# A change to a kernel

A Trainium2 kernel in raw Bass. Each change is traced through the code before it is run; then its result is given, and at the end why.

## The inputs

From the reference program:

~~~python
kernel_name = 'mk_adaln_d1_jaxref_r8_98c7db'
~~~

The reference program's inputs, by name, type and shape:

~~~text
L0_attn_x: float32 [4, 512, 128]
L0_attn_w_q: float32 [128, 128]
L0_attn_w_k: float32 [128, 128]
L0_attn_w_v: float32 [128, 128]
L0_attn_g_q: float32 [8]
L0_attn_g_k: float32 [8]
L0_attn_w_o: float32 [128, 128]
L0_attn_b_o: float32 [128]
L0_attn_gamma: float32 [128]
L0_attn_beta: float32 [128]
L0_ffn_Ws: float32 [128, 8]
L0_ffn_bs: float32 [8]
L0_ffn_Wg: float32 [8, 128, 344]
L0_ffn_Wu: float32 [8, 128, 344]
L0_ffn_Wd: float32 [8, 344, 128]
L0_c: float32 [4, 128]
L0_wmod: float32 [128, 768]
~~~

## The kernel

This version passes the check below. Parts that the changes do not touch are left out, as marked.

~~~python
from contextlib import ExitStack
import concourse.bass as bass
from concourse import mybir
ALU = mybir.AluOpType
ACT = mybir.ActivationFunctionType
AX_X = mybir.AxisListType.X
F32 = mybir.dt.float32
F32R = mybir.dt.float32r
I32 = mybir.dt.int32
U32 = mybir.dt.uint32
P = 128
HEADS = 16
QUADS = 4
LANES = 4
THRESHOLD = 0.27
SHARPNESS = 15.0
LN_EPS = 1e-5
NORM_EPS = 1e-12
RSQRT_MAGIC = 0x5F3759DF
def adaln_block(nc, x, w_q, w_k, w_v, g_q, g_k, w_o, b_o, gamma, beta, Ws, bs, Wg, Wu, Wd, c, wmod, out):
    B, T, D = x.shape
    HD = D // HEADS
    TT = T // P
    E, _, F = Wg.shape
    FC = -(-F // P)
    FLAST = F - (FC - 1) * P
    NT = B * TT
    STEPS = QUADS * TT
    assert D == P and HD == 8 and T == TT * P and LANES * QUADS == HEADS and TT == 4
    ctx = ExitStack()
    with ctx:
        def sb(name, shape, dt=F32):
            return ctx.enter_context(nc.sbuf_tensor(name, shape, dt))
        def sem(name):
            return ctx.enter_context(nc.semaphore(name))
# ... lines 36 to 38 left out
        sg = tanh[:, 2, :, 0:F]
        hid = tanh[:, 3, :, 0:FC * P]
        ident = sb("ident", [P, P])
# ... lines 42 to 56 left out
        mod = sb("mod", [P, B, 6, D])
        mtmp = sb("mtmp", [P, 2, D])
        gab = sb("gab", [P, B, D])
        wgh = sb("wgh", [P, E, F], F32R)
        wgl = sb("wgl", [P, E, F], F32R)
        wuh = sb("wuh", [P, E, F], F32R)
        wul = sb("wul", [P, E, F], F32R)
        wdh = sb("wdh", [P, E, FC, D], F32R)
        wdl = sb("wdl", [P, E, FC, D], F32R)
        wraw = sb("wraw", [P, 2, FC * D])
        iota8 = sb("iota8", [P, E])
        xin = sb("xin", [P, B, TT, D])
        x1 = xin
        h2T = sb("h2T", [P, TT, D])
        h2h = sb("h2h", [P, NT, P], F32R)
        h2l = sb("h2l", [P, NT, P], F32R)
        lg = sb("lg", [P, NT, E])
        st = sb("st", [P, TT, 6])
        mv = sb("mv", [P, TT, 2])
        ve = sb("ve", [P, TT])
        rstd = sb("rstd", [P, TT])
# ... lines 78 to 82 left out
        sq = sb("sq", [P, 2, TT, D])
# ... lines 84 to 87 left out
        ex = sb("ex", [P, 2, TT, HEADS, 2, 2, HD])
# ... lines 89 to 93 left out
        gvz = sb("gvz", [P, TT, QUADS, LANES, 32])
        QA = sb("QA", [P, QUADS, TT * P], F32R)
        KA = sb("KA", [P, QUADS, TT * P], F32R)
        GQT = sb("GQT", [P, TT * P])
# ... lines 98 to 102 left out
        ve2 = sb("ve2", [P, TT])
        rstd2 = sb("rstd2", [P, TT])
        h2 = sb("h2", [P, TT, D])
        topi = sb("topi", [P, NT, 8], U32)
        free = sq[:].rearrange("p a t d -> p (a t d)")
        top = free[:, 0:NT * 8].rearrange("p (t k) -> p t k", k=8)
        topf = free[:, NT * 8:NT * 16].rearrange("p (t k) -> p t k", k=8)
        wts = free[:, NT * 16:NT * 24].rearrange("p (t k) -> p t k", k=8)
        oh = free[:, NT * 24:NT * 40].rearrange("p (a t k) -> p a t k", a=2, k=8)
        w12 = free[:, NT * 40:NT * 42].rearrange("p (a t) -> p a t", a=2)
        dl = free[:, NT * 42:NT * 43]
        th = free[:, NT * 43:NT * 44]
        ytmp = sb("ytmp", [P, D])
        hTh = QA[:, 0:2, 0:FC * P].rearrange("p a (k q) -> p a k q", k=FC)
        hTl = KA[:, 0:2, 0:FC * P].rearrange("p a (k q) -> p a k q", k=FC)
        S = ctx.enter_context(nc.psum_tensor("S", [P, 2, 2, 512], F32))
        AV = ctx.enter_context(nc.psum_tensor("AV", [P, 512], F32))
        R = ctx.enter_context(nc.psum_tensor("R", [P, 3, 512], F32))
        s_c, s_wm, s_wqkv, s_small, s_bo = sem("s_c"), sem("s_wm"), sem("s_wqkv"), sem("s_small"), sem("s_bo")
# ... lines 122 to 124 left out
        out_stored = sem("out_stored")
# ... lines 126 to 152 left out
        ring_full = sem("ring_full")
        ring_free = sem("ring_free")
        operand_ready = sem("operand_ready")
        scores_ready = sem("scores_ready")
        tanh_ready = sem("tanh_ready")
# ... lines 158 to 161 left out
        rstd2_ready = sem("rstd2_ready")
        xh2_ready = sem("xh2_ready")
        h2_ready = sem("h2_ready")
        h2l_ready = sem("h2l_ready")
        split_ready = sem("split_ready")
        wsplit = sem("wsplit")
        wlo = sem("wlo")
        dl_ready = sem("dl_ready")
        th_ready = sem("th_ready")
        gu_ready = sem("gu_ready")
        silu_ready = sem("silu_ready")
        hid_ready = sem("hid_ready")
        hidT_ps = sem("hidT_ps")
        hTh_ready = sem("hTh_ready")
        hTl_ready = sem("hTl_ready")
        down_done = sem("down_done")
        y_ready = sem("y_ready")
        yo_ready = sem("yo_ready")
        xs = x.rearrange("b (p t) d -> p b t d", t=TT)
        outs = out.rearrange("b (p t) d -> p b t d", t=TT)
        NW = 2 * E
        def copies(a, u):
# ... lines 184 to 186 left out
        USE = {}
        order = []
        def use(*key):
            USE[key] = len(order)
            order.append(key)
# ... lines 192 to 226 left out
        def _(sp):
            sp.dma_start(wm[:], wmod).then_inc(s_wm, 16)
            sp.dma_start(xin[:, 0], xs[:, 0]).then_inc(s_x[0], 16)
            sp.dma_start(wqk[:, 0], w_q).then_inc(s_wqkv, 16)
            sp.dma_start(wqk[:, 1], w_k).then_inc(s_wqkv, 16)
            sp.dma_start(wv[:], w_v).then_inc(s_wqkv, 16)
            for lane in range(LANES):
                src = w_o.rearrange("(i j d) n -> j i d n", i=QUADS, j=LANES)[lane]
                for i in range(QUADS):
                    r0 = 32 * lane + HD * i
                    sp.dma_start(wo[r0:r0 + HD, :], src[i]).then_inc(s_wo, 16)
            for b in range(1, B):
                sp.dma_start(xin[:, b], xs[:, b]).then_inc(s_x[b], 16)
            sp.dma_start(bo[:], b_o.partition_broadcast(P)).then_inc(s_bo, 16)
            sp.wait_ge(consts_ready, 1)
            for n in range(3 * E):
                if n >= 2:
                    sp.wait_ge(wlo, n - 1)
                if n < NW:
                    W = Wg if n < E else Wu
                    sp.dma_start(wraw[:, n % 2, 0:F], W[n % E]).then_inc(s_raw[n % 2], 16)
                else:
                    e = n - NW
                    sp.dma_start(wraw[:, n % 2, 0:(FC - 1) * D],
                                 Wd[e, 0:(FC - 1) * P].rearrange("(k p) d -> p k d", p=P)).then_inc(s_raw[n % 2], 16)
                    sp.dma_start(wraw[0:FLAST, n % 2, (FC - 1) * D:FC * D],
                                 Wd[e, (FC - 1) * P:F]).then_inc(s_raw[n % 2], 16)
            for t in range(NT):
                sp.wait_ge(yo_ready, t + 1)
                sp.dma_start(outs[:, t // TT, t % TT], x1[:, t // TT, t % TT]).then_inc(out_stored, 16)
            sp.wait_ge(out_stored, 16 * NT)
        @block.gpsimd
        def _(pool):
            g = nc.gpsimd
            chain = [0]
            def link(ins):
                chain[0] += 1
                ins.then_inc(pool_chain, 1)
                pool.wait_ge(pool_chain, chain[0])
            link(g.memset(ident[:], 0.0))
            g.affine_select(out=ident[:], in_=ident[:], compare_op=ALU.not_equal, fill=1.0, base=0,
                            pattern=[[-1, P]], channel_multiplier=1).then_inc(ident_ready, 1)
            g.memset(mhalf[:], -0.5)
            g.memset(gvz[:], 0.0)
            g.memset(wraw[:], 0.0)
            g.memset(tanh_bias[:], -THRESHOLD * SHARPNESS)
            g.memset(ones[:], 1.0)
            g.iota(iota8[:], [[1, E]], base=0, channel_multiplier=0,
                   allow_small_or_imprecise_dtypes=True).then_inc(consts_ready, 1)
            pool.wait_ge(s_wqkv, 48)
            g.tensor_copy(wvp[:].rearrange("p (j i d) -> p i j d", j=LANES, i=QUADS),
                          wv[:].rearrange("p (i j d) -> p i j d", i=QUADS, j=LANES)).then_inc(wvp_ready, 1)
            def power(dst, src, ready, n):
                pool.wait_ge(ready, n)
                return g.tensor_tensor(dst, src, mhalf[:], ALU.pow)
            def weights(n):
                pool.wait_ge(wsplit, n + 1)
                if n < NW:
                    hi, lo = ((wgh, wgl), (wuh, wul))[n // E]
                    e = n % E
                    g.tensor_tensor(lo[:, e], wraw[:, n % 2, 0:F], hi[:, e].bitcast(F32),
                                    ALU.subtract).then_inc(wlo, 1)
                else:
                    e = n - NW
                    g.tensor_tensor(wdl[:, e].rearrange("p k d -> p (k d)"), wraw[:, n % 2],
                                    wdh[:, e].rearrange("p k d -> p (k d)").bitcast(F32),
                                    ALU.subtract).then_inc(wlo, 1)
# ... lines 294 to 343 left out
            def residual(b):
                if b >= 1:
                    pool.wait_ge(var2_ready, b)
                g.tensor_tensor(xb[:], xin[:, b], gab[:, b].unsqueeze(1).to_broadcast([P, TT, D]),
                                ALU.add).then_inc(xb_ready, 1)
            def modulate(b):
                pool.wait_ge(xh2_ready, b + 1)
                link(g.tensor_tensor(h2[:], h2[:], mod[:, b, 4].unsqueeze(1).to_broadcast([P, TT, D]), ALU.mult))
                g.tensor_tensor(h2[:], h2[:], mod[:, b, 3].unsqueeze(1).to_broadcast([P, TT, D]),
                                ALU.add).then_inc(h2_ready, 1)
            def h2_lo(b):
                pool.wait_ge(split_ready, b + 1)
                g.tensor_tensor(h2l[:, TT * b:TT * (b + 1)], h2T[:],
                                h2h[:, TT * b:TT * (b + 1)].bitcast(F32), ALU.subtract).then_inc(h2l_ready, 1)
            def norm2(b):
                power(rstd2[:], ve2[:], var2_ready, b + 1).then_inc(rstd2_ready, 1)
            pool.wait_ge(mod_ready, 1)
            pool.wait_ge(s_bo, 16)
            for b in range(B):
                g.tensor_tensor(gab[:, b], mod[:, b, 2], bo[:], ALU.mult).then_inc(gab_ready, 1)
            pool.wait_ge(s_small, 16 * 6)
            pool.wait_ge(gab_ready, B)
            norms(0)
            squares(0)
# ... lines 368 to 374 left out
            for b in range(B):
# ... lines 376 to 388 left out
                for _ in range(3 * E // B):
                    weights(n)
                    n += 1
                if b >= 1:
                    h2_lo(b - 1)
                if more:
                    gated(b + 1)
                    for i in range(QUADS - 1):
# ... lines 397 to 401 left out
            residual(B - 1)
            norm2(B - 1)
            modulate(B - 1)
            h2_lo(B - 1)
        @block.scalar
        def _(act):
            a = nc.scalar
            with nc.allow_non_contiguous_dma(reason="small transposed and column loads"):
                act.dma_start(cT[:], c.rearrange("b d -> d b")).then_inc(s_c, 16)
                act.dma_start(gam[:], gamma.rearrange("(d a) -> d a", a=1)).then_inc(s_small, 16)
                act.dma_start(bet[:], beta.rearrange("(d a) -> d a", a=1)).then_inc(s_small, 16)
            act.dma_start(gqk[:, 0], g_q.partition_broadcast(P)).then_inc(s_small, 16)
            act.dma_start(gqk[:, 1], g_k.partition_broadcast(P)).then_inc(s_small, 16)
            act.dma_start(ws[:], Ws).then_inc(s_small, 16)
            act.dma_start(bsb[:], bs.partition_broadcast(P)).then_inc(s_small, 16)
            act.wait_ge(s_c, 16)
            a.activation(siluc[:], cT[:], ACT.Silu).then_inc(silu_c_ready, 1)
            def gates(b):
                act.wait_ge(dots_ready, b + 1)
                if b >= 1:
                    act.wait_ge(gate_ready, b)
                a.activation(gt[:], dots[:], ACT.Tanh, scale=0.5).then_inc(gt_ready, 1)
            gates(0)
            act.wait_ge(consts_ready, 1)
            for b in range(B):
                for s in range(STEPS):
                    for pr in range(2):
                        n = 2 * (STEPS * b + s) + pr
                        act.wait_ge(scores_ready, n + 1)
                        if n >= 4:
                            act.wait_ge(av_done, (n - 4) // 2 + 1)
                        a.activation(tanh[:, n % 4], S[:, pr], ACT.Tanh, bias=tanh_bias[:, 0:1],
                                     scale=SHARPNESS).then_inc(tanh_ready, 1)
                    if s == 11 and b + 1 < B:
                        gates(b + 1)
            act.wait_ge(dl_ready, 1)
            a.activation(th, dl, ACT.Tanh, scale=0.5).then_inc(th_ready, 1)
            for n in range(NT * E):
                act.wait_ge(gu_ready, n + 1)
                if n >= 2:
                    act.wait_ge(hid_ready, n - 1)
                a.activation(sg[:, n % 2], S[:, n % 2, 0, 0:F], ACT.Silu).then_inc(silu_ready, 1)
        @block.vector
        def _(dve):
            v = nc.vector
            chain = [0]
            def link(ins):
                chain[0] += 1
                ins.then_inc(dve_chain, 1)
                dve.wait_ge(dve_chain, chain[0])
            def full(*key):
                dve.wait_ge(ring_full, USE[key] + 1)
                return R[:, USE[key] % 3]
            dve.wait_ge(silu_c_ready, 1)
# ... lines 456 to 482 left out
            def normalize(dst, src, mv, rstd, ready, n):
                dve.wait_ge(ready, n)
                for tt in range(TT):
                    last = v.tensor_scalar(dst[:, tt], src[:, tt], mv[:, tt, 0:1], rstd[:, tt:tt + 1],
                                           ALU.subtract, ALU.mult)
                return last
# ... lines 489 to 563 left out
            def fuse(b):
# ... lines 565 to 567 left out
                dve.wait_ge(ring_free, USE[("csum", b)] + 1)
                v.scalar_tensor_tensor(fT[:], AV[:], Cs[:, 0:1], GQT[:], ALU.add, ALU.mult).then_inc(fused_ready, 1)
            def post_x1(b):
                r = full("wo", b)
                dve.wait_ge(xb_ready, b + 1)
                v.tensor_tensor(x1[:, b], r[:].rearrange("p (t d) -> p t d", t=TT),
                                mod[:, b, 2].unsqueeze(1).to_broadcast([P, TT, D]), ALU.mult).then_inc(ring_free, 1)
                dve.wait_ge(ring_free, USE[("wo", b)] + 1)
                link(v.tensor_tensor(x1[:, b], x1[:, b], xb[:], ALU.add))
                stats(x1[:, b], st2, mv2, ve2, var2_ready)
            def post_norm(b):
                if b >= 1:
                    dve.wait_ge(ring_full, USE[("h2T", b - 1)] + 1)
                normalize(h2, x1[:, b], mv2, rstd2, rstd2_ready, b + 1).then_inc(xh2_ready, 1)
            def post_h2(b):
                r = full("h2T", b)
                if b >= 1:
                    dve.wait_ge(h2l_ready, b)
                v.tensor_copy(h2T[:].rearrange("p t d -> p (t d)"), r[:]).then_inc(ring_free, 1)
                dve.wait_ge(ring_free, USE[("h2T", b)] + 1)
                v.tensor_copy(h2h[:, TT * b:TT * (b + 1)], h2T[:]).then_inc(split_ready, 1)
                r = full("logit", b)
                v.tensor_tensor(lg[:, TT * b:TT * (b + 1)], r[:, 0:TT * E].rearrange("p (t e) -> p t e", e=E),
                                bsb[:].unsqueeze(1).to_broadcast([P, TT, E]), ALU.add).then_inc(ring_free, 1)
            def weights(n):
                dve.wait_ge(s_raw[n % 2], raw_count(n))
                if n < NW:
                    hi = (wgh, wuh)[n // E]
                    v.tensor_copy(hi[:, n % E], wraw[:, n % 2, 0:F]).then_inc(wsplit, 1)
                else:
                    v.tensor_copy(wdh[:, n - NW].rearrange("p k d -> p (k d)"), wraw[:, n % 2]).then_inc(wsplit, 1)
            def raw_count(n):
                return 16 * sum(1 if m < NW else 2 for m in range(n % 2, n + 1, 2))
# ... lines 601 to 643 left out
            post_norm(B - 1)
            post_h2(B - 1)
            dve.wait_ge(ring_free, len(order))
            for t in range(NT):
                last = v.max(top[:, t], lg[:, t])
            link(last)
            for t in range(NT):
                last = v.max_index(topi[:, t], top[:, t], lg[:, t])
            link(last)
            v.tensor_tensor(dl, top[:, :, 0], top[:, :, 1], ALU.subtract).then_inc(dl_ready, 1)
            link(v.tensor_copy(topf, topi[:]))
            dve.wait_ge(th_ready, 1)
            v.tensor_scalar(w12[:, 0], th, 0.5, 0.5, ALU.mult, ALU.add)
            link(v.tensor_scalar(w12[:, 1], th, -0.5, 0.5, ALU.mult, ALU.add))
            for k in range(2):
                link(v.tensor_tensor(oh[:, k], iota8[:].unsqueeze(1).to_broadcast([P, NT, E]),
                                     topf[:, :, k:k + 1].to_broadcast([P, NT, E]), ALU.is_equal))
                link(v.tensor_tensor(oh[:, k], oh[:, k], w12[:, k].unsqueeze(2).to_broadcast([P, NT, E]), ALU.mult))
            link(v.tensor_tensor(wts, oh[:, 0], oh[:, 1], ALU.add))
            def finish(t):
                dve.wait_ge(down_done, E * (t + 1))
                y = R[:, t % 2, 0:D]
                x1t = x1[:, t // TT, t % TT]
                link(v.tensor_tensor(ytmp[:], y, mod[:, t // TT, 5], ALU.mult))
                v.tensor_tensor(x1t, ytmp[:], x1t, ALU.add).then_inc(yo_ready, 1)
            link(v.memset(hid[:, :, F:FC * P], 0.0))
            N = NT * E
            for n in range(N + 1):
                if n < N:
                    t, e = n // E, n % E
                    dve.wait_ge(silu_ready, n + 1)
                    if n >= 2:
                        dve.wait_ge(hidT_ps, n - 1)
                    v.scalar_tensor_tensor(hid[:, n % 2, 0:F], sg[:, n % 2], wts[:, t, e:e + 1], S[:, n % 2, 1, 0:F],
                                           ALU.mult, ALU.mult).then_inc(hid_ready, 1)
                if n >= 1:
                    m = n - 1
                    dve.wait_ge(hidT_ps, m + 1)
                    if m >= 2:
                        dve.wait_ge(down_done, m - 1)
                    ps = (AV, R[:, 2])[m % 2]
                    v.tensor_copy(hTh[:, m % 2].rearrange("p k d -> p (k d)"), ps[:, 0:FC * P]).then_inc(hTh_ready, 1)
                    dve.wait_ge(hTh_ready, m + 1)
                    v.tensor_tensor(hTl[:, m % 2].rearrange("p k d -> p (k d)"), ps[:, 0:FC * P],
                                    hTh[:, m % 2].rearrange("p k d -> p (k d)").bitcast(F32),
                                    ALU.subtract).then_inc(hTl_ready, 1)
                    if m % E == 2 and m >= E:
                        finish(m // E - 1)
            finish(NT - 1)
        @block.tensor
        def _(pe):
            mm = nc.tensor.matmul
            def claim(*key):
                n = USE[key]
                if n >= 3:
                    pe.wait_ge(ring_free, n - 2)
                return R[:, n % 3]
            pe.wait_ge(silu_b_ready, 1)
            pe.wait_ge(s_wm, 16)
            for b in range(B):
                for half in range(2):
# ... lines 705 to 746 left out
            def values(b, s):
                i, kt = s // TT, s % TT
                if s == 0 and b >= 1:
                    pe.wait_ge(fused_ready, b)
                if kt == 0:
                    pe.wait_ge(gvz_ready, QUADS * b + i + 1)
                for lane in range(LANES):
                    n = 2 * (STEPS * b + s) + lane // 2
                    pe.wait_ge(tanh_ready, n + 1)
                    last = mm(AV[32 * lane:32 * lane + 32, :], gvz[:, kt, i, lane], tanh[:, n % 4, lane % 2],
                              start=s == 0, stop=s == STEPS - 1)
                last.then_inc(av_done, 1)
            def post(b, part):
                if part == 0:
                    pe.wait_ge(fused_ready, b + 1)
                    r = claim("wo", b)
                    for tt in range(TT):
                        last = mm(r[:, tt * P:(tt + 1) * P], fT[:, tt * P:(tt + 1) * P], wo[:], start=True, stop=True)
                    last.then_inc(ring_full, 1)
                elif part == 1:
                    pe.wait_ge(h2_ready, b + 1)
                    transposes(("h2T", b), lambda tt: h2[:, tt])
                else:
                    r = claim("logit", b)
                    pe.wait_ge(ring_free, USE[("h2T", b)] + 1)
                    for tt in range(TT):
                        last = mm(r[:, tt * E:(tt + 1) * E], h2T[:, tt], ws[:], start=True, stop=True)
                    last.then_inc(ring_full, 1)
# ... lines 775 to 782 left out
            for b in range(B):
                more = b + 1 < B
                for s in range(STEPS):
# ... lines 786 to 797 left out
                    if b >= 1 and s in (5, 8, 9):
                        pe.wait_ge(s_wo, 16 * HEADS)
                        post(b - 1, (5, 8, 9).index(s))
                    if more and s in (12, 13, 14):
# ... lines 802 to 804 left out
            values(B - 1, STEPS - 1)
            for part in range(3):
                post(B - 1, part)
            pe.wait_ge(h2l_ready, B)
            pe.wait_ge(tanh_ready, 2 * B * STEPS)
            pe.wait_ge(ring_free, len(order))
            pe.wait_ge(wlo, 3 * E)
            def up(n):
                t, e = n // E, n % E
                if n >= 2:
                    pe.wait_ge(hid_ready, n - 1)
                G, U = S[:, n % 2, 0, 0:F], S[:, n % 2, 1, 0:F]
                mm(G, h2h[:, t], wgh[:, e], start=True, stop=False)
                mm(G, h2h[:, t], wgl[:, e], start=False, stop=False)
                mm(U, h2h[:, t], wuh[:, e], start=True, stop=False)
                mm(U, h2h[:, t], wul[:, e], start=False, stop=False)
                mm(G, h2l[:, t], wgh[:, e], start=False, stop=True)
                mm(U, h2l[:, t], wuh[:, e], start=False, stop=True).then_inc(gu_ready, 1)
            def turn(n):
                pe.wait_ge(hid_ready, n + 1)
                if n >= 2:
                    pe.wait_ge(hTl_ready, n - 1)
                ps = (AV, R[:, 2])[n % 2]
                for k in range(FC):
                    last = nc.tensor.transpose(ps[:, k * P:(k + 1) * P], hid[:, n % 2, k * P:(k + 1) * P], ident[:])
                last.then_inc(hidT_ps, 1)
            def down(n):
                t, e = n // E, n % E
                pe.wait_ge(hTl_ready, n + 1)
                if e == 0 and t >= 2:
                    pe.wait_ge(yo_ready, t - 1)
                y = R[:, t % 2, 0:D]
                for k in range(FC):
                    rows = P if k < FC - 1 else FLAST
                    hi, lo = hTh[0:rows, n % 2, k], hTl[0:rows, n % 2, k]
                    mm(y, hi, wdh[0:rows, e, k], start=e == 0 and k == 0, stop=False)
                    mm(y, hi, wdl[0:rows, e, k], start=False, stop=False)
                    last = mm(y, lo, wdh[0:rows, e, k], start=False, stop=e == E - 1 and k == FC - 1)
                last.then_inc(down_done, 1)
            N = NT * E
            for n in range(N + 2):
                if n < N:
                    up(n)
                if 1 <= n <= N:
                    turn(n - 1)
                if n >= 2:
                    down(n - 2)
_INS = ["x", "w_q", "w_k", "w_v", "g_q", "g_k", "w_o", "b_o", "gamma", "beta"]
_FFN = ["Ws", "bs", "Wg", "Wu", "Wd"]
def kernel(**inputs):
    import numpy as np
    import concourse.bacc as bacc
    from concourse.bass_utils import run_bass_kernel_spmd
    nc = bacc.Bacc("TRN2", target_bir_lowering=False, num_devices=1)
    names = ["L0_attn_" + n for n in _INS] + ["L0_ffn_" + n for n in _FFN] + ["L0_c", "L0_wmod"]
    arrays, args = {}, []
    for name in names:
        a = np.ascontiguousarray(inputs[name])
        arrays[f"in_{name}"] = a
        args.append(nc.dram_tensor(f"in_{name}", a.shape, mybir.dt.from_np(a.dtype), kind="ExternalInput").ap())
    out = nc.dram_tensor("out_x", arrays["in_L0_attn_x"].shape, F32, kind="ExternalOutput").ap()
    adaln_block(nc, *args, out)
    r = run_bass_kernel_spmd(nc, [arrays], core_ids=[0])
    return r.results[0]["out_x"]
~~~

## The check

Each version is built for the chip and then run in the instruction-level simulator with its race detector on. The run must end, and the outputs must be finite and agree with the reference within bounds. A version can fail by a data race, a semaphore race, a deadlock, NaN or inf, wrong values, a read of memory that it has not written, or a refusal by the build. The simulator fills memory that was never written with NaN and refuses most reads of bytes that still belong to an earlier tile.

## Change 1, to the kernel above

~~~diff
--- before.py
+++ after.py
@@ -8,6 +8,7 @@
 F32R = mybir.dt.float32r
 I32 = mybir.dt.int32
 U32 = mybir.dt.uint32
+BF16 = mybir.dt.bfloat16
 P = 128
 HEADS = 16
 QUADS = 4
@@ -25,6 +26,10 @@
     FC = -(-F // P)
     FLAST = F - (FC - 1) * P
     NT = B * TT
+    TOP = 2
+    NK = TOP * NT
+    SLOTS = NK + E - 1
+    GRING = 4
     STEPS = QUADS * TT
     assert D == P and HD == 8 and T == TT * P and LANES * QUADS == HEADS and TT == 4
     ctx = ExitStack()
@@ -68,9 +73,9 @@
         xin = sb("xin", [P, B, TT, D])
         x1 = xin
         h2T = sb("h2T", [P, TT, D])
-        h2h = sb("h2h", [P, NT, P], F32R)
-        h2l = sb("h2l", [P, NT, P], F32R)
         lg = sb("lg", [P, NT, E])
+        h2rows = nc.dram_tensor("h2rows", (NT * P, D), F32, kind="Internal").ap()
+        yrows = nc.dram_tensor("yrows", ((NK + SLOTS) * P, D), F32, kind="Internal").ap()
         st = sb("st", [P, TT, 6])
         mv = sb("mv", [P, TT, 2])
         ve = sb("ve", [P, TT])
@@ -103,18 +108,48 @@
         ve2 = sb("ve2", [P, TT])
         rstd2 = sb("rstd2", [P, TT])
         h2 = sb("h2", [P, TT, D])
+        tri = sb("tri", [P, P], BF16)
+        onesq = sb("onesq", [P, P], BF16)
+        iotap = sb("iotap", [P, P], BF16)
+        iotas = sb("iotas", [P, SLOTS])
+        part1 = sb("part1", [P, 1])
+        knum = sb("knum", [P, 2, NK])
+        spare = sb("spare", [P, SLOTS])
+        top = sb("top", [P, NT, 8])
         topi = sb("topi", [P, NT, 8], U32)
-        free = sq[:].rearrange("p a t d -> p (a t d)")
-        top = free[:, 0:NT * 8].rearrange("p (t k) -> p t k", k=8)
-        topf = free[:, NT * 8:NT * 16].rearrange("p (t k) -> p t k", k=8)
-        wts = free[:, NT * 16:NT * 24].rearrange("p (t k) -> p t k", k=8)
-        oh = free[:, NT * 24:NT * 40].rearrange("p (a t k) -> p a t k", a=2, k=8)
-        w12 = free[:, NT * 40:NT * 42].rearrange("p (a t) -> p a t", a=2)
-        dl = free[:, NT * 42:NT * 43]
-        th = free[:, NT * 43:NT * 44]
-        ytmp = sb("ytmp", [P, D])
+        topf = sb("topf", [P, NT, 8])
+        dl = sb("dl", [P, NT])
+        th = sb("th", [P, NT])
+        w12 = sb("w12", [P, TOP, NT])
+        oh = sb("oh", [P, TOP, NT, E])
+        pick = sb("pick", [P, NT, E], BF16)
+        before = sb("before", [P, NT + 1, E], BF16)
+        tot = sb("tot", [P, 4, E])
+        toti = sb("toti", [P, E], I32)
+        tend = sb("tend", [P, E])
+        tbase = sb("tbase", [P, E])
+        slot3 = sb("slot3", [P, NT, E])
+        slotm = sb("slotm", [P, TOP, NT, E])
+        slot = sb("slot", [P, NK])
+        sloti = sb("sloti", [P, 3, NK], I32)
+        slotf = sb("slotf", [P, 2, NK])
+        lo1h = gvz[:].rearrange("p t i j e -> p (t i j e)").bitcast(BF16)[:, 0:NK * P].rearrange(
+            "p (n q) -> p n q", q=P)
+        hi1h = ex[:].rearrange("p a t h u v d -> p (a t h u v d)").bitcast(BF16)[:, 0:NK * 3 * SLOTS].rearrange(
+            "p (n a j) -> p n a j", n=NK, a=3)
+        eotc = sb("eotc", [P, SLOTS, E])
+        eotf = sb("eotf", [P, SLOTS])
+        eot = sb("eot", [P, SLOTS], I32)
+        inv = sb("inv", [P, 4, SLOTS])
+        gidx = sb("gidx", [P, SLOTS], I32)
+        sidx = sb("sidx", [P, SLOTS], I32)
+        xg = sb("xg", [P, GRING, D])
+        xTh = sb("xTh", [P, 2, P], F32R)
+        xTl = sb("xTl", [P, 2, P], F32R)
+        yv = sb("yv", [P, GRING, D])
         hTh = QA[:, 0:2, 0:FC * P].rearrange("p a (k q) -> p a k q", k=FC)
         hTl = KA[:, 0:2, 0:FC * P].rearrange("p a (k q) -> p a k q", k=FC)
+        y12 = ex[:].rearrange("p a t h u v d -> p a (t h u v d)").rearrange("p a (n d) -> p a n d", d=D)
         S = ctx.enter_context(nc.psum_tensor("S", [P, 2, 2, 512], F32))
         AV = ctx.enter_context(nc.psum_tensor("AV", [P, 512], F32))
         R = ctx.enter_context(nc.psum_tensor("R", [P, 3, 512], F32))
@@ -162,7 +197,20 @@
         rstd2_ready = sem("rstd2_ready")
         xh2_ready = sem("xh2_ready")
         h2_ready = sem("h2_ready")
-        h2l_ready = sem("h2l_ready")
+        h2_stored = sem("h2_stored")
+        route_in = sem("route_in")
+        rank_ready = sem("rank_ready")
+        onehot_ready = sem("onehot_ready")
+        inv_ready = sem("inv_ready")
+        idx_ready = sem("idx_ready")
+        gathered = [sem(f"gathered{i}") for i in range(GRING)]
+        scattered = [sem(f"scattered{i}") for i in range(GRING)]
+        xT_ps = sem("xT_ps")
+        xTh_ready = sem("xTh_ready")
+        xTl_ready = sem("xTl_ready")
+        y_loaded = [sem(f"y_loaded{b}") for b in range(B)]
+        y1_ready = sem("y1_ready")
+        mix_ready = sem("mix_ready")
         split_ready = sem("split_ready")
         wsplit = sem("wsplit")
         wlo = sem("wlo")
@@ -177,6 +225,9 @@
         down_done = sem("down_done")
         y_ready = sem("y_ready")
         yo_ready = sem("yo_ready")
+        XT0 = 512 - P
+        HP = (AV, R[:, 2])
+        assert F <= XT0
         xs = x.rearrange("b (p t) d -> p b t d", t=TT)
         outs = out.rearrange("b (p t) d -> p b t d", t=TT)
         NW = 2 * E
@@ -251,10 +302,16 @@
                                  Wd[e, 0:(FC - 1) * P].rearrange("(k p) d -> p k d", p=P)).then_inc(s_raw[n % 2], 16)
                     sp.dma_start(wraw[0:FLAST, n % 2, (FC - 1) * D:FC * D],
                                  Wd[e, (FC - 1) * P:F]).then_inc(s_raw[n % 2], 16)
-            for t in range(NT):
-                sp.wait_ge(yo_ready, t + 1)
-                sp.dma_start(outs[:, t // TT, t % TT], x1[:, t // TT, t % TT]).then_inc(out_stored, 16)
-            sp.wait_ge(out_stored, 16 * NT)
+            yr_v = yrows[0:NK * P].rearrange("(k b t p) d -> b k p t d", k=TOP, b=B, t=TT)
+            for i in range(GRING):
+                sp.wait_ge(scattered[i], 16 * len(range(i, SLOTS, GRING)))
+            for b in range(B):
+                for k in range(TOP):
+                    sp.dma_start(y12[:, k, TT * b:TT * (b + 1)], yr_v[b, k]).then_inc(y_loaded[b], 16)
+            for b in range(B):
+                sp.wait_ge(yo_ready, b + 1)
+                sp.dma_start(outs[:, b], x1[:, b]).then_inc(out_stored, 16)
+            sp.wait_ge(out_stored, 16 * B)
         @block.gpsimd
         def _(pool):
             g = nc.gpsimd
@@ -271,6 +328,20 @@
             g.memset(wraw[:], 0.0)
             g.memset(tanh_bias[:], -THRESHOLD * SHARPNESS)
             g.memset(ones[:], 1.0)
+            g.memset(onesq[:], 1.0)
+            g.memset(before[:, 0], 0.0)
+            link(g.memset(tri[:], 1.0))
+            g.affine_select(out=tri[:], in_=tri[:], compare_op=ALU.is_gt, fill=0.0, base=0,
+                            pattern=[[1, P]], channel_multiplier=-1)
+            g.iota(iotap[:], [[1, P]], base=0, channel_multiplier=0, allow_small_or_imprecise_dtypes=True)
+            g.iota(iotas[:], [[1, SLOTS]], base=0, channel_multiplier=0, allow_small_or_imprecise_dtypes=True)
+            g.iota(part1[:], [[0, 1]], base=1, channel_multiplier=1, allow_small_or_imprecise_dtypes=True)
+            g.iota(spare[:], [[P, SLOTS]], base=NK * P + 1, channel_multiplier=1,
+                   allow_small_or_imprecise_dtypes=True)
+            g.iota(knum[:, 0], [[0, TOP], [1, NT]], base=0, channel_multiplier=0,
+                   allow_small_or_imprecise_dtypes=True)
+            g.iota(knum[:, 1], [[NT, TOP], [0, NT]], base=0, channel_multiplier=0,
+                   allow_small_or_imprecise_dtypes=True)
             g.iota(iota8[:], [[1, E]], base=0, channel_multiplier=0,
                    allow_small_or_imprecise_dtypes=True).then_inc(consts_ready, 1)
             pool.wait_ge(s_wqkv, 48)
@@ -351,10 +422,9 @@
                 link(g.tensor_tensor(h2[:], h2[:], mod[:, b, 4].unsqueeze(1).to_broadcast([P, TT, D]), ALU.mult))
                 g.tensor_tensor(h2[:], h2[:], mod[:, b, 3].unsqueeze(1).to_broadcast([P, TT, D]),
                                 ALU.add).then_inc(h2_ready, 1)
-            def h2_lo(b):
-                pool.wait_ge(split_ready, b + 1)
-                g.tensor_tensor(h2l[:, TT * b:TT * (b + 1)], h2T[:],
-                                h2h[:, TT * b:TT * (b + 1)].bitcast(F32), ALU.subtract).then_inc(h2l_ready, 1)
+                pool.wait_ge(h2_ready, b + 1)
+                pool.dma_start(h2rows[TT * P * b:TT * P * (b + 1)].rearrange("(t p) d -> p t d", p=P),
+                               h2[:]).then_inc(h2_stored, 16)
             def norm2(b):
                 power(rstd2[:], ve2[:], var2_ready, b + 1).then_inc(rstd2_ready, 1)
             pool.wait_ge(mod_ready, 1)
@@ -389,8 +459,6 @@
                 for _ in range(3 * E // B):
                     weights(n)
                     n += 1
-                if b >= 1:
-                    h2_lo(b - 1)
                 if more:
                     gated(b + 1)
                     for i in range(QUADS - 1):
@@ -402,7 +470,22 @@
             residual(B - 1)
             norm2(B - 1)
             modulate(B - 1)
-            h2_lo(B - 1)
+            pool.wait_ge(h2_stored, 16 * B)
+            pool.wait_ge(idx_ready, 2)
+            def gather(j):
+                if j >= GRING:
+                    pool.wait_ge(xT_ps, j - GRING + 1)
+                pool.indirect_dma_start(xg[:, j % GRING], None, h2rows,
+                                        bass.IndirectOffsetOnAxis(ap=gidx[:, j:j + 1], axis=0)
+                                        ).then_inc(gathered[j % GRING], 16)
+            for j in range(GRING - 1):
+                gather(j)
+            for j in range(SLOTS):
+                if j + GRING - 1 < SLOTS:
+                    gather(j + GRING - 1)
+                pool.wait_ge(y_ready, j + 1)
+                pool.indirect_dma_start(yrows, bass.IndirectOffsetOnAxis(ap=sidx[:, j:j + 1], axis=0),
+                                        yv[:, j % GRING], None).then_inc(scattered[j % GRING], 16)
         @block.scalar
         def _(act):
             a = nc.scalar
@@ -435,12 +518,26 @@
                     if s == 11 and b + 1 < B:
                         gates(b + 1)
             act.wait_ge(dl_ready, 1)
-            a.activation(th, dl, ACT.Tanh, scale=0.5).then_inc(th_ready, 1)
-            for n in range(NT * E):
-                act.wait_ge(gu_ready, n + 1)
-                if n >= 2:
-                    act.wait_ge(hid_ready, n - 1)
-                a.activation(sg[:, n % 2], S[:, n % 2, 0, 0:F], ACT.Silu).then_inc(silu_ready, 1)
+            a.activation(th[:], dl[:], ACT.Tanh, scale=0.5).then_inc(th_ready, 1)
+            for j in range(SLOTS + 1):
+                if j < SLOTS:
+                    act.wait_ge(xT_ps, j + 1)
+                    a.activation(xTh[:, j % 2], S[:, j % 2, 0, XT0:XT0 + P], ACT.Copy).then_inc(xTh_ready, 1)
+                    act.wait_ge(gu_ready, j + 1)
+                    a.activation(sg[:, j % 2], S[:, j % 2, 0, 0:F], ACT.Silu).then_inc(silu_ready, 1)
+                if j >= 1:
+                    m = j - 1
+                    act.wait_ge(hidT_ps, m + 1)
+                    if m >= 2:
+                        act.wait_ge(down_done, m - 1)
+                    a.activation(hTh[:, m % 2].rearrange("p k d -> p (k d)"), HP[m % 2][:, 0:FC * P],
+                                 ACT.Copy).then_inc(hTh_ready, 1)
+            for b in range(B):
+                act.wait_ge(y_loaded[b], 16 * TOP)
+                for tt in range(TT):
+                    n = TT * b + tt
+                    last = a.activation(y12[:, 0, n], y12[:, 0, n], ACT.Copy, scale=w12[:, 0, n:n + 1])
+                last.then_inc(y1_ready, 1)
         @block.vector
         def _(dve):
             v = nc.vector
@@ -578,17 +675,35 @@
             def post_norm(b):
                 if b >= 1:
                     dve.wait_ge(ring_full, USE[("h2T", b - 1)] + 1)
+                if b >= 1:
+                    dve.wait_ge(h2_stored, 16 * b)
                 normalize(h2, x1[:, b], mv2, rstd2, rstd2_ready, b + 1).then_inc(xh2_ready, 1)
             def post_h2(b):
                 r = full("h2T", b)
                 if b >= 1:
-                    dve.wait_ge(h2l_ready, b)
+                    dve.wait_ge(ring_full, USE[("logit", b - 1)] + 1)
                 v.tensor_copy(h2T[:].rearrange("p t d -> p (t d)"), r[:]).then_inc(ring_free, 1)
-                dve.wait_ge(ring_free, USE[("h2T", b)] + 1)
-                v.tensor_copy(h2h[:, TT * b:TT * (b + 1)], h2T[:]).then_inc(split_ready, 1)
                 r = full("logit", b)
                 v.tensor_tensor(lg[:, TT * b:TT * (b + 1)], r[:, 0:TT * E].rearrange("p (t e) -> p t e", e=E),
                                 bsb[:].unsqueeze(1).to_broadcast([P, TT, E]), ALU.add).then_inc(ring_free, 1)
+                dve.wait_ge(ring_free, USE[("logit", b)] + 1)
+                choose(b)
+            def choose(b):
+                n0, n1 = TT * b, TT * (b + 1)
+                for n in range(n0, n1):
+                    last = v.max(top[:, n], lg[:, n])
+                link(last)
+                for n in range(n0, n1):
+                    last = v.max_index(topi[:, n], top[:, n], lg[:, n])
+                link(last)
+                link(v.tensor_copy(topf[:, n0:n1], topi[:, n0:n1]))
+                for k in range(TOP):
+                    last = v.tensor_tensor(oh[:, k, n0:n1], iota8[:].unsqueeze(1).to_broadcast([P, TT, E]),
+                                           topf[:, n0:n1, k:k + 1].to_broadcast([P, TT, E]), ALU.is_equal)
+                link(last)
+                link(v.tensor_tensor(pick[:, n0:n1], oh[:, 0, n0:n1], oh[:, 1, n0:n1], ALU.add))
+                for n in range(n0, n1):
+                    link(v.tensor_tensor(before[:, n + 1], before[:, n], pick[:, n], ALU.add))
             def weights(n):
                 dve.wait_ge(s_raw[n % 2], raw_count(n))
                 if n < NW:
@@ -644,52 +759,89 @@
             post_norm(B - 1)
             post_h2(B - 1)
             dve.wait_ge(ring_free, len(order))
-            for t in range(NT):
-                last = v.max(top[:, t], lg[:, t])
+            link(v.memset(hid[:, :, F:FC * P], 0.0))
+            v.tensor_tensor(dl[:], top[:, :, 0], top[:, :, 1], ALU.subtract).then_inc(dl_ready, 1)
+            dve.wait_ge(rank_ready, 1)
+            rank, total = R[:, 0, 0:NT * E], R[:, 0, NT * E:NT * E + E]
+            link(v.tensor_scalar(toti[:], total, float(P - 1), None, ALU.add))
+            link(v.tensor_scalar(toti[:], toti[:], 7, None, ALU.arith_shift_right))
+            link(v.tensor_copy(tot[:, 0], toti[:]))
+            cur = 0
+            for step in (1, 2, 4):
+                v.tensor_copy(tot[:, cur + 1, 0:step], tot[:, cur, 0:step])
+                link(v.tensor_tensor(tot[:, cur + 1, step:E], tot[:, cur, step:E], tot[:, cur, 0:E - step], ALU.add))
+                cur += 1
+            link(v.tensor_tensor(tbase[:], tot[:, 3], tot[:, 0], ALU.subtract))
+            link(v.tensor_scalar(tbase[:], tbase[:], float(P), None, ALU.mult))
+            link(v.tensor_tensor(slot3[:], rank.rearrange("p (n e) -> p n e", e=E),
+                                 tbase[:].unsqueeze(1).to_broadcast([P, NT, E]), ALU.add))
+            for k in range(TOP):
+                last = v.tensor_tensor(slotm[:, k], oh[:, k], slot3[:], ALU.mult)
             link(last)
-            for t in range(NT):
-                last = v.max_index(topi[:, t], top[:, t], lg[:, t])
-            link(last)
-            v.tensor_tensor(dl, top[:, :, 0], top[:, :, 1], ALU.subtract).then_inc(dl_ready, 1)
-            link(v.tensor_copy(topf, topi[:]))
+            link(v.tensor_reduce(slot[:], slotm[:].rearrange("p k n e -> p (k n) e"), AX_X, ALU.add))
+            link(v.tensor_copy(sloti[:, 0], slot[:]))
+            v.tensor_scalar(sloti[:, 1], sloti[:, 0], P - 1, None, ALU.bitwise_and)
+            link(v.tensor_scalar(sloti[:, 2], sloti[:, 0], 7, None, ALU.arith_shift_right))
+            link(v.tensor_copy(slotf[:], sloti[:, 1:3]))
+            link(v.tensor_tensor(hi1h[:, :, 2], iotas[:].unsqueeze(1).to_broadcast([P, NK, SLOTS]),
+                                 slotf[:, 1].unsqueeze(2).to_broadcast([P, NK, SLOTS]), ALU.is_equal))
+            v.tensor_scalar(hi1h[:, :, 0], hi1h[:, :, 2], part1[:, 0:1], None, ALU.mult)
+            v.tensor_tensor(hi1h[:, :, 1], hi1h[:, :, 2], knum[:, 0].unsqueeze(2).to_broadcast([P, NK, SLOTS]),
+                            ALU.mult)
+            v.tensor_tensor(hi1h[:, :, 2], hi1h[:, :, 2], knum[:, 1].unsqueeze(2).to_broadcast([P, NK, SLOTS]),
+                            ALU.mult)
+            for n in range(NK):
+                v.tensor_scalar(lo1h[:, n], iotap[:], slotf[:, 0, n:n + 1], None,
+                                ALU.is_equal).then_inc(onehot_ready, 1)
+            link(v.tensor_tensor(eotc[:], iotas[:].unsqueeze(2).to_broadcast([P, SLOTS, E]),
+                                 tot[:, 3].unsqueeze(1).to_broadcast([P, SLOTS, E]), ALU.is_ge))
+            link(v.tensor_reduce(eotf[:], eotc[:], AX_X, ALU.add))
+            v.tensor_scalar(eot[:], eotf[:], float(E - 1), None, ALU.min).then_inc(idx_ready, 1)
+            dve.wait_ge(inv_ready, 1)
+            got = R[:, 1, 0:3 * SLOTS].rearrange("p (a j) -> p a j", a=3)
+            link(v.tensor_copy(inv[:, 0:3], got))
+            link(v.tensor_scalar(inv[:, 3], inv[:, 1], float(P), -1.0, ALU.mult, ALU.add))
+            link(v.tensor_tensor(inv[:, 1], inv[:, 3], inv[:, 0], ALU.add))
+            v.tensor_scalar(gidx[:], inv[:, 1], 0.0, None, ALU.max)
+            link(v.scalar_tensor_tensor(inv[:, 2], inv[:, 2], float(P), inv[:, 1], ALU.mult, ALU.add))
+            link(v.tensor_scalar(inv[:, 0], inv[:, 0], 0.0, None, ALU.is_equal))
+            link(v.tensor_tensor(inv[:, 0], inv[:, 0], spare[:], ALU.mult))
+            v.tensor_tensor(sidx[:], inv[:, 0], inv[:, 2], ALU.add).then_inc(idx_ready, 1)
             dve.wait_ge(th_ready, 1)
-            v.tensor_scalar(w12[:, 0], th, 0.5, 0.5, ALU.mult, ALU.add)
-            link(v.tensor_scalar(w12[:, 1], th, -0.5, 0.5, ALU.mult, ALU.add))
-            for k in range(2):
-                link(v.tensor_tensor(oh[:, k], iota8[:].unsqueeze(1).to_broadcast([P, NT, E]),
-                                     topf[:, :, k:k + 1].to_broadcast([P, NT, E]), ALU.is_equal))
-                link(v.tensor_tensor(oh[:, k], oh[:, k], w12[:, k].unsqueeze(2).to_broadcast([P, NT, E]), ALU.mult))
-            link(v.tensor_tensor(wts, oh[:, 0], oh[:, 1], ALU.add))
-            def finish(t):
-                dve.wait_ge(down_done, E * (t + 1))
-                y = R[:, t % 2, 0:D]
-                x1t = x1[:, t // TT, t % TT]
-                link(v.tensor_tensor(ytmp[:], y, mod[:, t // TT, 5], ALU.mult))
-                v.tensor_tensor(x1t, ytmp[:], x1t, ALU.add).then_inc(yo_ready, 1)
-            link(v.memset(hid[:, :, F:FC * P], 0.0))
-            N = NT * E
-            for n in range(N + 1):
-                if n < N:
-                    t, e = n // E, n % E
-                    dve.wait_ge(silu_ready, n + 1)
-                    if n >= 2:
-                        dve.wait_ge(hidT_ps, n - 1)
-                    v.scalar_tensor_tensor(hid[:, n % 2, 0:F], sg[:, n % 2], wts[:, t, e:e + 1], S[:, n % 2, 1, 0:F],
-                                           ALU.mult, ALU.mult).then_inc(hid_ready, 1)
-                if n >= 1:
-                    m = n - 1
-                    dve.wait_ge(hidT_ps, m + 1)
-                    if m >= 2:
-                        dve.wait_ge(down_done, m - 1)
-                    ps = (AV, R[:, 2])[m % 2]
-                    v.tensor_copy(hTh[:, m % 2].rearrange("p k d -> p (k d)"), ps[:, 0:FC * P]).then_inc(hTh_ready, 1)
+            v.tensor_scalar(w12[:, 0], th[:], 0.5, 0.5, ALU.mult, ALU.add)
+            link(v.tensor_scalar(w12[:, 1], th[:], -0.5, 0.5, ALU.mult, ALU.add))
+            for j in range(SLOTS + 2):
+                if j < SLOTS:
+                    dve.wait_ge(xTh_ready, j + 1)
+                    v.tensor_tensor(xTl[:, j % 2], S[:, j % 2, 0, XT0:XT0 + P], xTh[:, j % 2].bitcast(F32),
+                                    ALU.subtract).then_inc(xTl_ready, 1)
+                    dve.wait_ge(silu_ready, j + 1)
+                    if j >= 2:
+                        dve.wait_ge(hidT_ps, j - 1)
+                    v.tensor_tensor(hid[:, j % 2, 0:F], sg[:, j % 2], S[:, j % 2, 1, 0:F],
+                                    ALU.mult).then_inc(hid_ready, 1)
+                if 1 <= j <= SLOTS:
+                    m = j - 1
                     dve.wait_ge(hTh_ready, m + 1)
-                    v.tensor_tensor(hTl[:, m % 2].rearrange("p k d -> p (k d)"), ps[:, 0:FC * P],
+                    v.tensor_tensor(hTl[:, m % 2].rearrange("p k d -> p (k d)"), HP[m % 2][:, 0:FC * P],
                                     hTh[:, m % 2].rearrange("p k d -> p (k d)").bitcast(F32),
                                     ALU.subtract).then_inc(hTl_ready, 1)
-                    if m % E == 2 and m >= E:
-                        finish(m // E - 1)
-            finish(NT - 1)
+                if j >= 2:
+                    m = j - 2
+                    dve.wait_ge(down_done, m + 1)
+                    if m >= GRING:
+                        dve.wait_ge(scattered[m % GRING], 16 * (m // GRING))
+                    v.tensor_copy(yv[:, m % GRING], R[:, m % 2, 0:D]).then_inc(y_ready, 1)
+            for b in range(B):
+                dve.wait_ge(y1_ready, b + 1)
+                for tt in range(TT):
+                    n = TT * b + tt
+                    last = v.scalar_tensor_tensor(y12[:, 0, n], y12[:, 1, n], w12[:, 1, n:n + 1], y12[:, 0, n],
+                                                  ALU.mult, ALU.add)
+                link(last)
+                y = y12[:, 0, TT * b:TT * (b + 1)]
+                link(v.tensor_tensor(y, y, mod[:, b, 5].unsqueeze(1).to_broadcast([P, TT, D]), ALU.mult))
+                v.tensor_tensor(x1[:, b], y, x1[:, b], ALU.add).then_inc(yo_ready, 1)
         @block.tensor
         def _(pe):
             mm = nc.tensor.matmul
@@ -805,50 +957,71 @@
             values(B - 1, STEPS - 1)
             for part in range(3):
                 post(B - 1, part)
-            pe.wait_ge(h2l_ready, B)
-            pe.wait_ge(tanh_ready, 2 * B * STEPS)
-            pe.wait_ge(ring_free, len(order))
+            pe.wait_ge(dl_ready, 1)
+            rank = R[:, 0, 0:NT * E]
+            mm(rank, onesq[:], before[:, 0:NT].rearrange("p n e -> p (n e)"), start=True, stop=False)
+            mm(rank, tri[:], pick[:].rearrange("p n e -> p (n e)"), start=False, stop=True)
+            mm(R[:, 0, NT * E:NT * E + E], onesq[:], before[:, NT], start=True, stop=True).then_inc(rank_ready, 1)
+            for n in range(NK):
+                pe.wait_ge(onehot_ready, n + 1)
+                last = mm(R[:, 1, 0:3 * SLOTS], lo1h[:, n], hi1h[:, n].rearrange("p a j -> p (a j)"),
+                          start=n == 0, stop=n == NK - 1)
+            last.then_inc(inv_ready, 1)
             pe.wait_ge(wlo, 3 * E)
-            def up(n):
-                t, e = n // E, n % E
-                if n >= 2:
-                    pe.wait_ge(hid_ready, n - 1)
-                G, U = S[:, n % 2, 0, 0:F], S[:, n % 2, 1, 0:F]
-                mm(G, h2h[:, t], wgh[:, e], start=True, stop=False)
-                mm(G, h2h[:, t], wgl[:, e], start=False, stop=False)
-                mm(U, h2h[:, t], wuh[:, e], start=True, stop=False)
-                mm(U, h2h[:, t], wul[:, e], start=False, stop=False)
-                mm(G, h2l[:, t], wgh[:, e], start=False, stop=True)
-                mm(U, h2l[:, t], wuh[:, e], start=False, stop=True).then_inc(gu_ready, 1)
-            def turn(n):
-                pe.wait_ge(hid_ready, n + 1)
-                if n >= 2:
-                    pe.wait_ge(hTl_ready, n - 1)
-                ps = (AV, R[:, 2])[n % 2]
+            pe.wait_ge(idx_ready, 2)
+            def expert(j):
+                return nc.tensor.value_load(eot[0:1, j:j + 1], min_val=0, max_val=E - 1)
+            def turn_x(j):
+                pe.wait_ge(gathered[j % GRING], 16 * (j // GRING + 1))
+                if j >= 2:
+                    pe.wait_ge(hid_ready, j - 1)
+                nc.tensor.transpose(S[:, j % 2, 0, XT0:XT0 + P], xg[:, j % GRING], ident[:]).then_inc(xT_ps, 1)
+            def up(j, e):
+                pe.wait_ge(xTl_ready, j + 1)
+                G, U = S[:, j % 2, 0, 0:F], S[:, j % 2, 1, 0:F]
+                hi, lo = xTh[:, j % 2], xTl[:, j % 2]
+                def w(t):
+                    return t[:, bass.ds(e, 1)].rearrange("p a f -> p (a f)")
+                mm(G, hi, w(wgh), start=True, stop=False)
+                mm(G, hi, w(wgl), start=False, stop=False)
+                mm(U, hi, w(wuh), start=True, stop=False)
+                mm(U, hi, w(wul), start=False, stop=False)
+                mm(G, lo, w(wgh), start=False, stop=True)
+                mm(U, lo, w(wuh), start=False, stop=True).then_inc(gu_ready, 1)
+            def turn(j):
+                pe.wait_ge(hid_ready, j + 1)
+                if j >= 2:
+                    pe.wait_ge(hTl_ready, j - 1)
                 for k in range(FC):
-                    last = nc.tensor.transpose(ps[:, k * P:(k + 1) * P], hid[:, n % 2, k * P:(k + 1) * P], ident[:])
+                    last = nc.tensor.transpose(HP[j % 2][:, k * P:(k + 1) * P], hid[:, j % 2, k * P:(k + 1) * P],
+                                               ident[:])
                 last.then_inc(hidT_ps, 1)
-            def down(n):
-                t, e = n // E, n % E
-                pe.wait_ge(hTl_ready, n + 1)
-                if e == 0 and t >= 2:
-                    pe.wait_ge(yo_ready, t - 1)
-                y = R[:, t % 2, 0:D]
+            def down(j, e):
+                pe.wait_ge(hTl_ready, j + 1)
+                if j >= 2:
+                    pe.wait_ge(y_ready, j - 1)
+                y = R[:, j % 2, 0:D]
+                def w(t, k, rows):
+                    return t[0:rows, bass.ds(e, 1), k].rearrange("p a d -> p (a d)")
                 for k in range(FC):
                     rows = P if k < FC - 1 else FLAST
-                    hi, lo = hTh[0:rows, n % 2, k], hTl[0:rows, n % 2, k]
-                    mm(y, hi, wdh[0:rows, e, k], start=e == 0 and k == 0, stop=False)
-                    mm(y, hi, wdl[0:rows, e, k], start=False, stop=False)
-                    last = mm(y, lo, wdh[0:rows, e, k], start=False, stop=e == E - 1 and k == FC - 1)
+                    hi, lo = hTh[0:rows, j % 2, k], hTl[0:rows, j % 2, k]
+                    mm(y, hi, w(wdh, k, rows), start=k == 0, stop=False)
+                    mm(y, hi, w(wdl, k, rows), start=False, stop=False)
+                    last = mm(y, lo, w(wdh, k, rows), start=False, stop=k == FC - 1)
                 last.then_inc(down_done, 1)
-            N = NT * E
-            for n in range(N + 2):
-                if n < N:
-                    up(n)
-                if 1 <= n <= N:
-                    turn(n - 1)
-                if n >= 2:
-                    down(n - 2)
+            es = {}
+            turn_x(0)
+            for j in range(SLOTS + 2):
+                if j < SLOTS:
+                    es[j] = expert(j)
+                    up(j, es[j])
+                if 1 <= j <= SLOTS:
+                    turn(j - 1)
+                if j + 1 < SLOTS:
+                    turn_x(j + 1)
+                if j >= 2:
+                    down(j - 2, es[j - 2])
 _INS = ["x", "w_q", "w_k", "w_v", "g_q", "g_k", "w_o", "b_o", "gamma", "beta"]
 _FFN = ["Ws", "bs", "Wg", "Wu", "Wd"]
 def kernel(**inputs):
~~~

### Trace

1. Hunks in order.
- Constants: BF16, TOP=2, NK=2·NT, SLOTS=NK+E-1, GRING=4.
- Buffers: `h2h`/`h2l` go; DRAM `h2rows` and `yrows` come. Routing buffers are added, `lo1h` lies over `gvz`, and `hi1h` and `y12` lie over `ex`.
- Semaphores: `h2_stored`, `rank_ready`, `onehot_ready`, `inv_ready`, `idx_ready`, `gathered[4]`, `scattered[4]`, `xT_*`, `y_loaded[b]`, `y1_ready`.
- SP: waits for all scatters, loads `y12`, stores `x1` per batch.
- Pool: new constants, store of `h2`, gathers and scatters. `h2_lo` goes.
- ACT: copies to `xTh` and `hTh`, Silu, scaling of `y12`.
- DVE: `choose`, ranking, inversion, slot loop, mix.
- PE: rank and inversion matmuls, a slot loop with a register expert index.

2. Sizes. The three doubling steps (1, 2, 4) and `v.max` over `lg` fit E=8. `ex` has 2·4·16·2·2·8=4096 floats, or 8192 bf16. With B=2, `hi1h` needs 16·3·23=1104; with B=4 it needs 32·3·39=3744. `gvz` has 2048 floats, or 4096 bf16, and `lo1h` needs 2048 or 4096. `y12` gives 16 tiles per half, enough for NT of 8 or 16. SBUF loses `h2h`, `h2l` (1 KiB per tile together) and `ytmp`, and gains rings of 2+2+1 KiB and small tables, so growth is small.

3. Is the rank right? `tri` keeps 1 where m-p > 0, so `tri.T @ pick` counts earlier partitions strictly. `onesq.T @ before[n]` counts all earlier tiles. Counts in `before` stay at most NT, exact in bf16. The total's `start=True` clears the bits of bank R0 after the rank group has finished; the Trainium skill (PSUM page) says that only bits are cleared, not data. The rank values survive.

4. Slot arithmetic. (total+127)>>7 gives tiles per expert, and the inclusive sum sits in `tot[:,3]` after three steps. Each step's copy is followed by a linked add on the same engine, whose strict FIFO makes the add's wait cover the copy. The sum of ceilings is at most NK+7 = SLOTS, so no slot index runs out.

5. Inversion. Row a=0 gives p+1, a=1 gives n, a=2 gives k·NT; all are small integers, exact in bf16. inv3 = 128n-1, inv1 = 128n+p, and an empty cell gives -1. `gidx` is max(.,0). `sidx` is 128·k·NT+128n+p, or spare-1 = 128·NK+128j+p. The largest is below (NK+SLOTS)·128. Rows are unique inside a scatter and across scatters, which meets the DMA page's demand for unique indices. Every one of the first NK·128 rows is written before `y12` loads it.

6. Is a value read before its write has landed in this chain? `hi1h[:, :, 2]` is linked before its readers. `lo1h` carries `onehot_ready`, and being later on the queue it covers `hi1h`. `inv` steps are linked, and `gidx` is unlinked but precedes `sidx`, whose increment takes `idx_ready` to 2; PE and Pool both wait for 2, which covers `eot` also. Closed.

7. Constants. `before[:, 0]`, `tri`, `onesq` and `iotap` are written ahead of `iota8` with `consts_ready`. DVE reaches `choose(0)` only after `rstd2_ready`, issued later by Pool. The memset of `tri` is linked before `affine_select`. `before[:, 0]` is thus written under its name.

8. Reuse of `h2` and `h2T`. `post_norm(b)` waits for `ring_full` of the former h2T and for `h2_stored` 16·b. `post_h2(b)` waits for `ring_full` of logit b-1, the remaining reader of `h2T`. `choose(b)` waits for `ring_free` past logit b, covering `lg`. The store follows `h2_ready` b+1. The removed `h2l_ready` wait protected only a reader that is gone.

9. Start of PE's tail. The removed waits on `ring_free` and `tanh_ready` are replaced by `dl_ready`, which DVE raises after `ring_free` reaches `len(order)`; `values` already waited for every tanh pair. `before` and `pick` are linked before `dl`. Where `ex` is last read lies in left-out lines; the printed ring wait shows the ring uses evacuated, and nothing printed reads it later.

10. S banks. F ≤ 384, so G and xT share a bank on disjoint columns. For j=0: `turn_x(0)` writes S[0,0], ACT copies to `xTh`, DVE reads it after `xTh_ready` 1, and `up(0)` waits for `xTl_ready` 1. G's `start=True` then clears bits that no one needs. For j=5, `turn_x(5)` waits for `hid_ready` 4, so hid 3, and with it silu 3, is done with parity 1. Its `xT_ps` comes after `up(4)` in PE order, so overwriting `xTh[1]` is after `up(3)`. No pair of engines meets in one bank.

11. HP and R banks. `turn(j)` waits for `hTl_ready` j-1, hence both ACT and DVE have left HP[j%2]. `down(j)` waits for `y_ready` j-1. ACT's `hTh` m waits for `down_done` m-1, and DVE's `hTl` inherits that through `hTh_ready`. Down(0) and down(1) use R0 and R1, whose rank and `got` reads lie before `idx_ready` 2.

12. Can the loop hang? PE trip j: up(j), turn(j-1), turn_x(j+1), down(j-2). `turn(j-1)` needs hid j-1, in DVE trip j-1. `down(j-2)` needs hTl j-2, DVE trip j-1, whose hTh comes from ACT trip j-1 and needs turn(j-2), PE trip j-1. `gather(j+1)` is issued in Pool trip j-2, after scatter j-3, which needs y j-3 and down j-3, PE trip j-1. Last trips: with SLOTS=23, DVE trip 24 copies y 22 and PE trip 24 runs down(22). The order is acyclic.

13. DMA semaphores. `gathered[j%4]` gets its next increment only after `xT_ps` j+1, itself after PE's wait. DVE's y m waits for `scattered` 16·(m//4) before scatter m can be issued. So each semaphore has one DMA in flight, as the DMA page wants. SP waits for 16 times each ring's count. `y_loaded[b]` takes two DMAs and is waited at the full 32.

14. Do adjacent scatters race in `yrows`? They are unordered, but their actual rows are disjoint by step 5. A detector that took the whole tensor as written would object; nothing printed decides that.

15. Legality. `eot` is int32 for `value_load`, bounded 0..7. `xTh`, `xTl`, `hTh`, `hTl` are written as F32R. ACT reads PSUM and writes SBUF; Pool touches no PSUM. The `iota` for `knum` gives a two-level pattern to a flat [P, NK] view with equal count, and `bitcast(BF16)` halves whole floats: builder behaviour, small risk. ACT Copy with a [P,1] scale fits scale·in+bias.

16. Finish. `w12` is linked before the slot loop, reaching ACT through y, scatter and load. `y12[:,0]` passes ACT, `y1_ready`, then DVE linked, then `yo_ready`. Weights w12·y summed equal the old weighting of hid before the linear down step.

17. No fault is found. The riskiest new access is the scatter into `yrows`, closed by the unique `sidx` values, the ring waits, and SP's full waits on `scattered[i]`. The forecast is a pass, with residual risk in the builder's shape checks and in how the detector sees indirect writes.

Verdict before the run: it passes the check (chance of passing: 75 in 100).

### Result

The version passed the check.

## Why change 1 passed

A near version failed with a data race:

~~~text
RaceCondition: Single-core race (core 0)
WRITE(yrows) without proper synchronization with prior op WRITE(yrows) that updates scattered3 to 144, but this WRITE only waited on scattered3 >= 128. Both are SDMA packets (numbered per (queue, engine) ring, over the whole run, in the order their producers registered them): prior is packet #78 on SWDGE queue 0 (qPoolDynamic) engine 7; current is packet #79 on SWDGE queue 0 (qPoolDynamic) engine 7: same ring (engine 7), but no packet from #78 up to (not including) #79 carries DMB or WB, and a bit on the later packet itself orders nothing before it. Remedy: DMB or WB on the earlier packet (or  [cut]
[cut]
~~~

From that version to this one:

~~~diff
--- before.py
+++ after.py
@@ -76,5 +76,5 @@
         lg = sb("lg", [P, NT, E])
         h2rows = nc.dram_tensor("h2rows", (NT * P, D), F32, kind="Internal").ap()
-        yrows = nc.dram_tensor("yrows", (NK * P + P, D), F32, kind="Internal").ap()
+        yrows = nc.dram_tensor("yrows", ((NK + SLOTS) * P, D), F32, kind="Internal").ap()
         st = sb("st", [P, TT, 6])
         mv = sb("mv", [P, TT, 2])
@@ -115,4 +115,5 @@
         part1 = sb("part1", [P, 1])
         knum = sb("knum", [P, 2, NK])
+        spare = sb("spare", [P, SLOTS])
         top = sb("top", [P, NT, 8])
         topi = sb("topi", [P, NT, 8], U32)
@@ -336,4 +337,6 @@
             g.iota(iotas[:], [[1, SLOTS]], base=0, channel_multiplier=0, allow_small_or_imprecise_dtypes=True)
             g.iota(part1[:], [[0, 1]], base=1, channel_multiplier=1, allow_small_or_imprecise_dtypes=True)
+            g.iota(spare[:], [[P, SLOTS]], base=NK * P + 1, channel_multiplier=1,
+                   allow_small_or_imprecise_dtypes=True)
             g.iota(knum[:, 0], [[0, TOP], [1, NT]], base=0, channel_multiplier=0,
                    allow_small_or_imprecise_dtypes=True)
@@ -802,7 +805,6 @@
             v.tensor_scalar(gidx[:], inv[:, 1], 0.0, None, ALU.max)
             link(v.scalar_tensor_tensor(inv[:, 2], inv[:, 2], float(P), inv[:, 1], ALU.mult, ALU.add))
-            link(v.tensor_scalar(inv[:, 0], inv[:, 0], 0.0, part1[:, 0:1], ALU.is_equal, ALU.mult))
-            link(v.tensor_scalar(inv[:, 3], inv[:, 0], 0.0, float(NK * P), ALU.is_gt, ALU.mult))
-            link(v.tensor_tensor(inv[:, 0], inv[:, 0], inv[:, 3], ALU.add))
+            link(v.tensor_scalar(inv[:, 0], inv[:, 0], 0.0, None, ALU.is_equal))
+            link(v.tensor_tensor(inv[:, 0], inv[:, 0], spare[:], ALU.mult))
             v.tensor_tensor(sidx[:], inv[:, 0], inv[:, 2], ALU.add).then_inc(idx_ready, 1)
             dve.wait_ge(th_ready, 1)
~~~

The weakest place is where unused expert slots send their rows. For an empty cell `inv[:, 0]` becomes 1 through `ALU.is_equal`, `inv[:, 2]` is -1, and `spare[:, j]` holds NK·128+1+128j+p, so `sidx` is NK·128+128j+p: a row of its own for each slot and partition. `yrows` has NK+SLOTS blocks of 128 rows to hold them.

The near version multiplied by `part1` and added `NK * P`, which gives NK·128+p whatever the slot. Two slots with an empty cell on the same partition then wrote the same row. The only wait on earlier scatters, `dve.wait_ge(scattered[m % GRING], 16 * (m // GRING))`, orders a slot behind the one four before it, not behind its neighbour. In the message the prior write brings `scattered3` to 144, which is slot 35 (16·9). The current one knew only 128, the value slot 35's own copy had waited for, so it is likely slot 36. That implies B=4 and SLOTS=39, likely.

The rule, from the message and the DMA page: two DMAs on one ring with no wait or explicit drain between them, and no DMB or WB on the earlier packet, are not ordered in their writes, so the rows they write must be disjoint. The colliding rows lie past `yrows[0:NK * P]` and are never loaded back.

On a chip. No chip run of this version is shown, and a pass in the simulator leaves that open.

The trace in hindsight. The forecast was right. Step 5 decided it: "Rows are unique inside a scatter and across scatters" is exactly what separates this version from the near one.

Step 2 is false in "rings of 2+2+1 KiB": `xg` and `yv` take 2 KiB each, and `xTh` with `xTl` take 1 KiB each, so 2+2+2 KiB.

Step 14's doubt is settled: a detector that took the whole of `yrows` as written would have objected here too. The pass also settles step 15's doubt about the `knum` iota and the bitcast views for the build. Step 9 leaned on left-out lines for the last reads of `ex`.

To carry over. When several indirect scatters into one DRAM tensor can be in flight, compute the destination rows of the padding entries as well, and check that they differ across scatters, not only inside one.
